# Counting-sort position accumulation shared with GpSimd, attention one-hot construction moved to ScalarE, and reordered ScalarE work in the attention pipeline

A Trainium2 kernel in raw Bass, reviewed for correctness before it was run.

## The reference

~~~python
import numpy as np
import jax
import jax.numpy as jnp
def _softmax(x, axis=-1):
    return jax.nn.softmax(x, axis=axis)
def _gelu(x):
    return jax.nn.gelu(x, approximate=True)
def _silu(x):
    return jax.nn.silu(x)
def _sigmoid(x):
    return jax.nn.sigmoid(x)
def _layernorm(x, axis=-1, eps=1e-05):
    m = jnp.mean(x, axis=axis, keepdims=True)
    v = jnp.var(x, axis=axis, keepdims=True)
    return (x - m) / jnp.sqrt(v + eps)
def _scatter_add(tgt, idx, src, axis=0):
    return tgt.at[idx].add(src)
def _segment_sum(src, seg, n):
    return jax.ops.segment_sum(src, seg, n)
kernel_name = 'mk_gnn_preln_d2_gnn_r8_4cc603'
def setup_inputs(seed: int=0):
    np.random.seed(seed)
    _w = jnp.asarray
    def _rec_inputs():
        import jax
        import jax.numpy as jnp
        _gk = jax.random.key(seed)
        x = -0.000202 + 1 * jax.random.normal(jax.random.fold_in(_gk, 1), (6250, 64), jnp.float32)
        _s = jax.random.randint(jax.random.fold_in(_gk, 2), (100000,), 0, 6250, jnp.int32)
        _d = jax.random.randint(jax.random.fold_in(_gk, 3), (100000,), 0, 6250, jnp.int32)
        _loop = jnp.arange(6250, dtype=jnp.int32)
        src = jnp.concatenate([_s, _d, _loop])
        dst = jnp.concatenate([_d, _s, _loop])
        _o = jnp.argsort(dst, stable=True)
        src = src[_o]
        dst = dst[_o]
        edge_attr_16 = 0.000216709 + 1.00012 * jax.random.normal(jax.random.fold_in(_gk, 11), (206250, 16), jnp.float32)
        edge_weight = jax.random.uniform(jax.random.fold_in(_gk, 13), (206250,), jnp.float32, 0.0, 0.999999)
        return (x, src, dst, edge_attr_16, edge_weight)
    x, src, dst, edge_attr_16, edge_weight = _rec_inputs()
    def _L0_gnn_setup():
        import jax, jax.numpy as jnp
        import numpy as np
        N = 12500
        E = 200000
        F_IN = 64
        F_HID = 128
        F_EDGE = 16
        CUTOFF = 5.0
        IN_DIM = 2 * F_IN + F_EDGE + 1
        key = jax.random.key(seed)
        ks = jax.random.split(key, 12)
        def lin(k, fan_in, fan_out):
            bound = 1.0 / np.sqrt(fan_in)
            kw, kb = jax.random.split(k)
            W = jax.random.uniform(kw, (fan_in, fan_out), jnp.float32, -bound, bound)
            b = jax.random.uniform(kb, (fan_out,), jnp.float32, -bound, bound)
            return (W, b)
        x = jax.random.normal(ks[0], (N, F_IN), jnp.float32)
        edge_index = jax.random.randint(ks[1], (2, E), 0, N, jnp.int32)
        edge_weight = jax.random.uniform(ks[2], (E,), jnp.float32)
        edge_attr = jax.random.normal(ks[3], (E, F_EDGE), jnp.float32)
        ew1, eb1 = lin(ks[4], IN_DIM, F_HID)
        ew2, eb2 = lin(ks[5], F_HID, F_HID)
        nw1, nb1 = lin(ks[6], F_IN + F_HID, F_HID)
        nw2, nb2 = lin(ks[7], F_HID, F_IN)
        return {'x': x, 'edge_index': edge_index, 'edge_weight': edge_weight, 'edge_attr': edge_attr, 'ew1': ew1, 'eb1': eb1, 'ew2': ew2, 'eb2': eb2, 'nw1': nw1, 'nb1': nb1, 'nw2': nw2, 'nb2': nb2}
    _L0_gnn_all = _L0_gnn_setup()
    _L0_gnn_in = {k: v for k, v in _L0_gnn_all.items() if k in ('ew1', 'eb1', 'ew2', 'eb2', 'nw1', 'nb1', 'nw2', 'nb2')}
    del _L0_gnn_all
    def _L1_gnn_setup():
        import jax, jax.numpy as jnp
        import numpy as np
        N = 12500
        E = 200000
        IN_DIM = 64
        HID = 32
        HEADS = 4
        OUT_DIM = 64
        NEG_SLOPE = 0.2
        EPS = 1e-16
        def _glorot(key, shape):
            fan_in, fan_out = (shape[0], shape[-1])
            lim = jnp.sqrt(6.0 / (fan_in + fan_out))
            return jax.random.uniform(key, shape, jnp.float32, -lim, lim)
        def _segment_softmax(e, seg, num_segments):
            m = jax.ops.segment_max(e, seg, num_segments=num_segments)
            ex = jnp.exp(e - m[seg])
            s = jax.ops.segment_sum(ex, seg, num_segments=num_segments)
            return ex / (s[seg] + EPS)
        def _gat_layer(x, src, dst, W, a_src, a_dst, b, heads, ch, concat):
            n = x.shape[0]
            h = (x @ W).reshape(n, heads, ch)
            alpha_src = jnp.sum(h * a_src, axis=-1)
            alpha_dst = jnp.sum(h * a_dst, axis=-1)
            e = alpha_src[src] + alpha_dst[dst]
            e = jnp.where(e > 0, e, NEG_SLOPE * e)
            alpha = _segment_softmax(e, dst, n)
            msg = h[src] * alpha[:, :, None]
            out = jax.ops.segment_sum(msg, dst, num_segments=n)
            out = out.reshape(n, heads * ch) if concat else out.mean(axis=1)
            return out + b
        key = jax.random.key(seed)
        ks = jax.random.split(key, 12)
        x = jax.random.normal(ks[0], (N, IN_DIM), jnp.float32)
        edge_index = jax.random.randint(ks[1], (2, E), 0, N, jnp.int32)
        W1 = _glorot(ks[2], (IN_DIM, HEADS * HID))
        a_src1 = _glorot(ks[3], (1, HEADS, HID)) * 0.1
        a_dst1 = _glorot(ks[4], (1, HEADS, HID)) * 0.1
        b1 = jnp.zeros((HEADS * HID,), jnp.float32)
        W2 = _glorot(ks[5], (HEADS * HID, OUT_DIM))
        a_src2 = _glorot(ks[6], (1, 1, OUT_DIM)) * 0.1
        a_dst2 = _glorot(ks[7], (1, 1, OUT_DIM)) * 0.1
        b2 = jnp.zeros((OUT_DIM,), jnp.float32)
        return {'x': x, 'edge_index': edge_index, 'W1': W1, 'a_src1': a_src1, 'a_dst1': a_dst1, 'b1': b1, 'W2': W2, 'a_src2': a_src2, 'a_dst2': a_dst2, 'b2': b2}
    _L1_gnn_all = _L1_gnn_setup()
    _L1_gnn_in = {k: v for k, v in _L1_gnn_all.items() if k in ('W1', 'a_src1', 'a_dst1', 'b1', 'W2', 'a_src2', 'a_dst2', 'b2')}
    del _L1_gnn_all
    return {'x': x, 'src': src, 'dst': dst, 'edge_attr_16': edge_attr_16, 'edge_weight': edge_weight, 'L0_gnn_ew1': _L0_gnn_in['ew1'], 'L0_gnn_eb1': _L0_gnn_in['eb1'], 'L0_gnn_ew2': _L0_gnn_in['ew2'], 'L0_gnn_eb2': _L0_gnn_in['eb2'], 'L0_gnn_nw1': _L0_gnn_in['nw1'], 'L0_gnn_nb1': _L0_gnn_in['nb1'], 'L0_gnn_nw2': _L0_gnn_in['nw2'], 'L0_gnn_nb2': _L0_gnn_in['nb2'], 'L1_gnn_W1': _L1_gnn_in['W1'], 'L1_gnn_a_src1': _L1_gnn_in['a_src1'], 'L1_gnn_a_dst1': _L1_gnn_in['a_dst1'], 'L1_gnn_b1': _L1_gnn_in['b1'], 'L1_gnn_W2': _L1_gnn_in['W2'], 'L1_gnn_a_src2': _L1_gnn_in['a_src2'], 'L1_gnn_a_dst2': _L1_gnn_in['a_dst2'], 'L1_gnn_b2': _L1_gnn_in['b2']}
def reference(x, src, dst, edge_attr_16, edge_weight, L0_gnn_ew1, L0_gnn_eb1, L0_gnn_ew2, L0_gnn_eb2, L0_gnn_nw1, L0_gnn_nb1, L0_gnn_nw2, L0_gnn_nb2, L1_gnn_W1, L1_gnn_a_src1, L1_gnn_a_dst1, L1_gnn_b1, L1_gnn_W2, L1_gnn_a_src2, L1_gnn_a_dst2, L1_gnn_b2):
    import jax
    import jax.numpy as jnp
    def _L0_gnn_ref(x, edge_index, edge_weight, edge_attr, ew1, eb1, ew2, eb2, nw1, nb1, nw2, nb2):
        import jax, jax.numpy as jnp
        import numpy as np
        N = 12500
        E = 200000
        F_IN = 64
        F_HID = 128
        F_EDGE = 16
        CUTOFF = 5.0
        IN_DIM = 2 * F_IN + F_EDGE + 1
        row, col = (edge_index[0], edge_index[1])
        d_raw = (edge_weight / CUTOFF)[:, None]
        edge_input = jnp.concatenate([x[row], x[col], edge_attr, d_raw], axis=-1)
        h = jax.nn.silu(edge_input @ ew1 + eb1)
        m_ij = jax.nn.silu(h @ ew2 + eb2)
        agg = jax.ops.segment_sum(m_ij, row, num_segments=x.shape[0])
        node_in = jnp.concatenate([x, agg], axis=-1)
        upd = jax.nn.silu(node_in @ nw1 + nb1) @ nw2 + nb2
        return x + upd
    def _L1_gnn_ref(x, edge_index, W1, a_src1, a_dst1, b1, W2, a_src2, a_dst2, b2):
        import jax, jax.numpy as jnp
        import numpy as np
        N = 12500
        E = 200000
        IN_DIM = 64
        HID = 32
        HEADS = 4
        OUT_DIM = 64
        NEG_SLOPE = 0.2
        EPS = 1e-16
        def _glorot(key, shape):
            fan_in, fan_out = (shape[0], shape[-1])
            lim = jnp.sqrt(6.0 / (fan_in + fan_out))
            return jax.random.uniform(key, shape, jnp.float32, -lim, lim)
        def _segment_softmax(e, seg, num_segments):
            m = jax.ops.segment_max(e, seg, num_segments=num_segments)
            ex = jnp.exp(e - m[seg])
            s = jax.ops.segment_sum(ex, seg, num_segments=num_segments)
            return ex / (s[seg] + EPS)
        def _gat_layer(x, src, dst, W, a_src, a_dst, b, heads, ch, concat):
            n = x.shape[0]
            h = (x @ W).reshape(n, heads, ch)
            alpha_src = jnp.sum(h * a_src, axis=-1)
            alpha_dst = jnp.sum(h * a_dst, axis=-1)
            e = alpha_src[src] + alpha_dst[dst]
            e = jnp.where(e > 0, e, NEG_SLOPE * e)
            alpha = _segment_softmax(e, dst, n)
            msg = h[src] * alpha[:, :, None]
            out = jax.ops.segment_sum(msg, dst, num_segments=n)
            out = out.reshape(n, heads * ch) if concat else out.mean(axis=1)
            return out + b
        n = x.shape[0]
        loops = jnp.arange(n, dtype=edge_index.dtype)
        src = jnp.concatenate([edge_index[0], loops])
        dst = jnp.concatenate([edge_index[1], loops])
        h = _gat_layer(x, src, dst, W1, a_src1, a_dst1, b1, HEADS, HID, True)
        h = jax.nn.relu(h)
        h = _gat_layer(h, src, dst, W2, a_src2, a_dst2, b2, 1, OUT_DIM, False)
        return h
    edge_index = jnp.stack([src, dst])
    h = jnp.maximum(_layernorm(x, axis=-1), 0.0)
    x = x + _L0_gnn_ref(h, edge_index, edge_weight, edge_attr_16, L0_gnn_ew1, L0_gnn_eb1, L0_gnn_ew2, L0_gnn_eb2, L0_gnn_nw1, L0_gnn_nb1, L0_gnn_nw2, L0_gnn_nb2)
    h = jnp.maximum(_layernorm(x, axis=-1), 0.0)
    x = x + _L1_gnn_ref(h, edge_index, L1_gnn_W1, L1_gnn_a_src1, L1_gnn_a_dst1, L1_gnn_b1, L1_gnn_W2, L1_gnn_a_src2, L1_gnn_a_dst2, L1_gnn_b2)
    return x
_drawn_inputs = setup_inputs
def setup_inputs(seed=0):
    import zlib
    import numpy as np
    out = dict(_drawn_inputs(seed))
    spreads = {'L1_gnn_b1': (0.0, 0.1), 'L1_gnn_b2': (0.0, 0.1)}
    factors = {'edge_attr_16': 3.194,
     'edge_weight': 200.0,
     'L0_gnn_nb1': 6.772,
     'L1_gnn_a_src1': 22.065,
     'L1_gnn_a_dst1': 200.0,
     'L1_gnn_a_src2': 200.0,
     'L1_gnn_a_dst2': 200.0}
    for name, (base, spread) in spreads.items():
        noise = np.random.default_rng([zlib.crc32(name.encode()), seed]).standard_normal(out[name].shape)
        drawn = base * np.exp(spread * noise) if base else spread * noise
        out[name] = jnp.asarray(drawn.astype(out[name].dtype))
    for name, factor in factors.items():
        out[name] = (out[name] * factor).astype(out[name].dtype)
    return out
~~~

## The kernel before

This version passed the check below.

Parts that the change does not touch are left out, as marked.

~~~python
import concourse.bass as bass
from concourse import mybir
from contextlib import ExitStack, contextmanager
F32 = mybir.dt.float32
BF16 = mybir.dt.bfloat16
I32 = mybir.dt.int32
ALU = mybir.AluOpType
ACT = mybir.ActivationFunctionType
AX = mybir.AxisListType
P = 128
N_NODES, N_EDGES = 6250, 206250
F_IN, F_HID, F_EDGE, CUTOFF = 64, 128, 16, 5.0
HEADS, CH, OUT_DIM, SLOPE = 4, 32, 64, 0.2
NT = -(-N_NODES // P)
NB = NT + 1
LANE_BITS = 7
COLS = -(-N_EDGES // P // 52) * 52
U = 4
GE = P * U
GE_BITS = 9
GROUPS = (N_EDGES + NT * (GE - 1)) // GE + 1
ROW_GROUPS = GROUPS + 2
BATCH = 26
REC = F_EDGE + 4
KX = F_IN + REC
BIG = float(2 ** 100)
PEEL = 8
UNROLL = 4
CODE = 16
CODE_WORDS = CODE // 2
SLOTS = 8
MAX_STEPS, LOGIT_STEPS = 10, 4
N_WEIGHTS = 19
LAYERS = ((HEADS, CH), (1, OUT_DIM))
LINEAR = COLS * P
def part_words(heads):
    return -(-3 * heads // 2)
def row_words(heads, ch):
    return part_words(heads) + heads * (ch + 1)
class Group:
# ... lines 41 to 76 left out
class Chain:
# ... lines 78 to 83 left out
    @contextmanager
    def loop(self, times, per):
        first = self.count
        with self.eng.Fori(0, times) as i:
# ... lines 88 to 91 left out
def gnn_kernel(nc, x, src, dst, dst_next, attr, ew, ew1, eb1, ew2, eb2, nw1, nb1, nw2, nb2,
               W1, a_src1, a_dst1, b1, W2, a_src2, a_dst2, b2, out):
    ctx = ExitStack()
    with ctx:
        def sb(name, shape, dt=F32):
            return ctx.enter_context(nc.sbuf_tensor(name, shape, dt))[tuple(slice(None) for _ in shape)]
        def pb(name):
            return ctx.enter_context(nc.psum_tensor(name, [P, 512], F32))[:, :]
        def sem(name):
            return ctx.enter_context(nc.semaphore(name))
        def dram(name, shape, dt=F32):
            return nc.dram_tensor(name, shape, dt, kind="Internal").ap()
# ... lines 104 to 164 left out
        ARENA = 22900
        arena = sb("arena", [P, ARENA])
        def carve(start, shape, dt=F32):
# ... lines 168 to 171 left out
            v = arena[:, start:start + words]
            assert start + words <= ARENA, (start, shape)
            if dt != F32:
                v = v.bitcast(dt)
# ... lines 176 to 178 left out
        at = 0
        src_i, at = carve(at, [COLS], I32)
        dst_i, at = carve(at, [COLS], I32)
        weight, at = carve(at, [COLS])
        bucket, at = carve(at, [COLS])
        lane_s, at = carve(at, [COLS])
        edge_d, at = carve(at, [COLS, 2])
        pos_s, at = carve(at, [COLS], I32)
        pos_d, at = carve(at, [COLS], I32)
        pos_f, at = carve(at, [COLS])
        hit, at = carve(at, [COLS])
        rank, at = carve(at, [COLS])
        dst_c, at = carve(at, [COLS], I32)
        attr_in = [None, None]
        rec_out = [None, None]
        rec2_out = [sb(f"rec2_out{k}", [P, BATCH, 2]) for k in range(2)]
        where = [sb(f"where{k}", [P, BATCH], I32) for k in range(2)]
        for k in range(2):
            rec_out[k], at = carve(at, [BATCH, REC])
            attr_in[k], at = carve(at, [BATCH, F_EDGE])
        FILL = 227
        assert ROW_GROUPS * GE % (P * FILL) == 0
        blank_s = acc[:, 0:FILL * REC].rearrange("p (r w) -> p r w", w=REC)
        blank_d = acc[:, FILL * REC:FILL * REC + U * 2].rearrange("p (r w) -> p r w", w=2)
        at = 0
        own_parts, at = carve(at, [NT, 3, F_HID], BF16)
        xg, at = carve(at, [4, U, KX])
        hot, at = carve(at, [4, U, P], BF16)
        hot_f, at = carve(at, [4, U, P])
        hot_t, at = carve(at, [2, GE], BF16)
        x_t, at = carve(at, [2, GE])
        mid_e, at = carve(at, [2, GE])
        msg, at = carve(at, [2, U, F_HID])
        lane_e, at = carve(at, [2, U], BF16)
        at = 0
        a_hot, at = carve(at, [SLOTS, U, P], BF16)
        a_hot_f, at = carve(at, [4, U, P])
        turned, at = carve(at, [SLOTS, 2, GE], BF16)
        lane_int, at = carve(at, [4, U], I32)
        lane_bits, at = carve(at, [4, U, CODE], I32)
        ids, at = carve(at, [SLOTS, U, 2])
        a_lane, at = carve(at, [4, U], BF16)
        logit, at = carve(at, [4, U * HEADS])
        logit2, at = carve(at, [4, U * HEADS])
        part_max, at = carve(at, [4, HEADS])
        new_max, at = carve(at, [4, HEADS])
        new_shift, at = carve(at, [4, HEADS])
        shrink, at = carve(at, [SLOTS, HEADS])
        left, at = carve(at, [4, HEADS])
        look, at = carve(at, [4, 3 * 2 * HEADS], BF16)
        g_rows, at = carve(at, [SLOTS, U * (CODE_WORDS + row_words(*LAYERS[0]))])
        g_msg, at = carve(at, [4, U * (F_HID + HEADS)])
        ps_all = ctx.enter_context(nc.psum_tensor("ps_all", [P, 8 * 512], F32))[:, :]
        ps = [ps_all[:, 512 * n:512 * (n + 1)] for n in range(8)]
# ... lines 233 to 251 left out
        def _(sp):
# ... lines 253 to 308 left out
            for n, (heads, ch) in enumerate(LAYERS):
# ... lines 310 to 315 left out
                def load_ids(of):
# ... lines 317 to 321 left out
                    if g.back(SLOTS).exists():
                        sp.wait_ge(S("a_lane_ready"), g.back(SLOTS).done(2))
                        sp.sem_inc(S("sp_go"), 1)
                        sp.wait_ge(S(f"gathered_{r}"), g.back(SLOTS).uses(SLOTS, 16 * U))
# ... lines 326 to 334 left out
        def _(pool):
# ... lines 336 to 346 left out
            pool.iota(group_no, [[1, ROW_GROUPS]], base=0, channel_multiplier=0,
                      allow_small_or_imprecise_dtypes=True).then_inc(S("const1"), 1)
            pool.iota(lane_no, [[0, CODE]], base=0, channel_multiplier=1).then_inc(S("const1"), 1)
            pool.memset(blank_s, 0.0).then_inc(S("blank0"), 1)
            pool.memset(blank_d, 0.0).then_inc(S("blank0"), 1)
# ... lines 352 to 358 left out
            def tile_inputs(ready, count, name, sources, transposed, before=0):
                pool.wait_ge(S(ready), count)
                def copy(of):
# ... lines 362 to 366 left out
                    at = 0
                    for rows, width in sources:
                        pool.tensor_copy(tile_in[:, g.slot(2), at:at + width],
                                         rows[:, bass.ds(g.at, 1), 0:width].rearrange("p a f -> p (a f)")
                                         ).then_inc(S(name), 1)
                        at += width
                pipelined(pool, NT, 0, copy, before)
            pool.wait_ge(S("pick0"), 2)
            for n, (heads, _) in enumerate(LAYERS):
                for part in range(3):
                    pool.affine_select(out=picks[n], in_=picks[n], compare_op=ALU.not_equal, fill=1.0,
                                       base=-CODE - heads * part, pattern=[[-1, heads], [0, P]],
                                       channel_multiplier=1).then_inc(S("picks_ready"), 1)
                    pool.wait_ge(S("picks_ready"), 3 * n + part + 1)
            fills = ROW_GROUPS * GE // (P * FILL)
            pool.wait_ge(S("blank_s_out"), 16 * fills)
            with pool.Fori(0, COLS // BATCH // 2) as i:
                for k in range(2):
                    pool.wait_ge(S("staged_s"), 2 * i + k + 1)
                    pool.sem_inc(S("pool_go"), 1)
                    for c in range(BATCH):
                        pool.indirect_dma_start(
                            rec_s, bass.IndirectOffsetOnAxis(ap=where[k][:, c:c + 1], axis=0),
                            rec_out[k][:, c, :], None).then_inc(S(f"sorted_s_slot{k}"), 16)
            for k in range(2):
                pool.wait_ge(S(f"sorted_s_slot{k}"), 16 * COLS // 2)
            pool.sem_inc(S("sorted_s"), 1)
            pool.wait_ge(S("pos_ready_d"), 1)
            in_order = pool.value_load(is_sorted[0:1, 0:1], min_val=0, max_val=1)
            with pool.If(in_order):
                pool.dma_start(rec_d[0:LINEAR, :].rearrange("(p j) w -> p (j w)", p=P),
                               edge_d.rearrange("p j w -> p (j w)")).then_inc(S("copied_d"), 16)
                pool.wait_ge(S("copied_d"), 16)
            with pool.Else():
                def scatter_d(i):
                    for k in range(2):
# ... lines 403 to 416 left out
                for k in range(2):
                    pool.wait_ge(S(f"sorted_d_slot{k}"), 16 * COLS // 2)
            pool.wait_ge(S("blank_d_out"), 16)
            pool.sem_inc(S("sorted_d"), 1)
# ... lines 421 to 438 left out
            for n, (heads, ch) in enumerate(LAYERS):
# ... lines 440 to 444 left out
                def gather_rows(of):
# ... lines 446 to 449 left out
                    if g.back(SLOTS).exists():
                        pool.wait_ge(S("msg_ready"), g.back(SLOTS).done())
                        pool.wait_ge(S("turned"), g.back(SLOTS).done())
                    pool.wait_ge(S(f"ids_in_{r}"), g.uses(SLOTS, 16))
                    pool.sem_inc(S("pool_go"), 1)
# ... lines 455 to 461 left out
        def _(act):
# ... lines 463 to 465 left out
            def stage(i):
                for k in range(2):
# ... lines 468 to 472 left out
                    act.activation(rec[:, :, F_EDGE + 1], lane_s[:, cols], ACT.Copy).then_inc(S("staging"), 1)
                    act.activation(rec[:, :, F_EDGE + 2].bitcast(I32), dst_c[:, cols], ACT.Copy).then_inc(S("staging"), 1)
                    act.activation(where[k], pos_s[:, cols], ACT.Copy).then_inc(S("staging"), 1)
                    act.wait_ge(S(f"attr_in{k}"), 16 * i + 16)
# ... lines 477 to 493 left out
            def edge_mlp(of):
# ... lines 495 to 501 left out
                if g is not None:
                    act.wait_ge(S("hot_ready"), g.done())
                    if g.back(4).exists():
                        act.wait_ge(S("summed"), g.back(4).done())
                    act.activation(hot_f[:, g.slot(4)], hot[:, g.slot(4)], ACT.Copy).then_inc(S("hot_f_ready"), 1)
                    act.wait_ge(S("hidden1"), g.done())
                    if g.back(2).exists():
# ... lines 509 to 534 left out
            for n, (heads, ch) in enumerate(LAYERS):
                width = heads * ch
                k_in = F_IN if n == 0 else F_HID
                def gat_tiles(of):
                    g = of(0)
                    if g is not None:
                        act.wait_ge(S("gat_t"), g.done())
                        if g.back(2).exists():
                            act.wait_ge(S("gat_mm"), g.back(2).done())
                        act.activation(tile_t[0:k_in, g.slot(2), 0, :], ps[g.slot(2)][0:k_in, 0:P], ACT.Copy).then_inc(S("gat_tt"), 1)
                pipelined(act, NT, 0, gat_tiles, n * NT)
                def attend(of):
                    g = of(5)
                    if g is not None:
                        act.wait_ge(S("max_step"), g.done(MAX_STEPS))
                        if g.back(SLOTS).exists():
                            act.wait_ge(S("a_shrunk"), g.back(SLOTS).done())
                        act.activation(shrink[:, g.slot(SLOTS), 0:heads], left[:, g.slot(4), 0:heads], ACT.Exp
                                       ).then_inc(S("shrink_ready"), 1)
                    g = of(1)
                    if g is not None:
                        act.wait_ge(S("turned"), g.done())
                        if g.back(SLOTS).exists():
                            act.wait_ge(S("looked_up"), g.back(SLOTS).done())
                            act.wait_ge(S(f"shown{(heads - 1) // 2}"), g.back(SLOTS).done())
                        bank = ps[(4, 7)[g.slot(2)]].bitcast(BF16)
                        act.activation(turned[0:CODE + 3 * heads, g.slot(SLOTS), 1, :], bank[0:CODE + 3 * heads, GE:2 * GE], ACT.Copy
                                       ).then_inc(S("turned_copied"), 1)
                        act.activation(turned[:, g.slot(SLOTS), 0, :], bank[:, 0:GE], ACT.Copy).then_inc(S("turned_copied"), 1)
                    g = of(6)
                    if g is not None:
                        if g.back(4).exists():
                            act.wait_ge(S("a_summed"), g.back(4).done())
                        act.activation(a_hot_f[:, g.slot(4)], a_hot[:, g.slot(SLOTS)], ACT.Copy).then_inc(S("a_hot_f_ready"), 1)
                        act.wait_ge(S("logit_step"), g.done(LOGIT_STEPS))
                        m = g_msg[:, g.slot(4), 0:U * (width + heads)].rearrange("p (u h c) -> p u h c", u=U, h=heads)
                        act.activation(m[:, :, :, ch], logit[:, g.slot(4), 0:U * heads].rearrange("p (u h) -> p u h", u=U), ACT.Exp
                                       ).then_inc(S("exp_ready"), 1)
                attention_pipeline(act, 6, attend, n)
        @block.tensor
        def _(pe):
            pe.wait_ge(S("const1"), 5)
            pe.wait_ge(S("lane_code_ready"), 1)
            pe.transpose(ps[5][:, 0:P], lane_code, ident).then_inc(S("lane_code_t"), 1)
            for k in range(2):
                pe.wait_ge(S("counts_ready"), k + 1)
                pe.matmul(ps[7][:, 0:NB], lower, counts, start=True, stop=True)
                pe.matmul(ps[7][:, 256:256 + NB], ones, counts, start=True, stop=True).then_inc(S("prefix_ready"), 1)
            pe.wait_ge(S("falls_ready"), 1)
            pe.matmul(ps[6][:, 0:1], ones, falls, start=True, stop=True).then_inc(S("falls_summed"), 1)
# ... lines 585 to 683 left out
            for n, (heads, ch) in enumerate(LAYERS):
                row, width = row_words(heads, ch), heads * ch
                k_in = F_IN if n == 0 else F_HID
                def gat_tiles(of):
# ... lines 688 to 694 left out
                    if g is not None:
                        pe.wait_ge(S("gat_tt"), g.done())
                        if g.back(2).exists():
                            pe.wait_ge(S("gat_copied"), g.back(2).done())
                        pe.matmul(ps[2 + g.slot(2)][:, 0:width], tile_t[0:k_in, g.slot(2), 0, :], gat_w[n], start=True, stop=True).then_inc(S("gat_mm"), 1)
                pipelined(pe, NT, 1, gat_tiles, n * NT)
                step = CODE_WORDS + row
                pe.wait_ge(S("table_ready"), n + 1)
                pe.wait_ge(S("codes_in"), 1)
                def attend(of):
                    g = of(1)
                    if g is not None:
                        r = g.slot(SLOTS)
                        bank = ps[(4, 7)[g.slot(2)]].bitcast(BF16)
                        if g.back(2).exists():
                            pe.wait_ge(S("turned_copied"), g.back(2).done(2))
                        pe.wait_ge(S("a_hot_ready"), g.done())
                        for u in range(U):
                            pe.transpose(bank[:, u * P:(u + 1) * P], a_hot[:, r, u, :], ident_b)
                        pe.wait_ge(S("code_ready"), g.done(2))
                        pe.wait_ge(S(f"gathered_{r}"), g.uses(SLOTS, 16 * U))
                        for u in range(U):
                            mm = pe.transpose(bank[:, GE + u * P:GE + (u + 1) * P],
                                              g_rows[:, r, u * step:u * step + P // 2].bitcast(BF16), ident_b)
                        mm.then_inc(S("turned"), 1)
                    g = of(5)
                    if g is not None:
                        pe.wait_ge(S("max_step"), g.done(MAX_STEPS))
                        if g.back(1).exists():
                            pe.wait_ge(S("logit_step"), g.back(1).done(LOGIT_STEPS))
                        lk = look[:, g.slot(4), 0:6 * heads].rearrange("p (k w) -> p k w", k=3)
                        for u in range(U):
# ... lines 727 to 731 left out
                    if g is not None:
                        out_w = width + heads
                        pe.wait_ge(S("a_hot_f_ready"), g.done())
                        pe.wait_ge(S("msg_ready"), g.done())
                        if g.back(1).exists():
# ... lines 737 to 756 left out
        def _(dve):
# ... lines 758 to 779 left out
            for order, (name, key, lane, pos) in enumerate((("s", src_i, lane_s, pos_s), ("d", dst_i, None, pos_d))):
                dve.wait_ge(S("src_in" if order == 0 else "dst_in"), 16)
                link(dve.tensor_scalar(rank.bitcast(I32), key, LANE_BITS, None, ALU.arith_shift_right))
                link(dve.tensor_copy(bucket, rank.bitcast(I32)))
# ... lines 784 to 788 left out
                else:
                    dve.wait_ge(S("next_in"), 16)
                    link(dve.tensor_tensor(hit, key, pos_d, ALU.is_gt))
                    link(dve.tensor_reduce(falls, hit, op=ALU.add, axis=AX.X))
                    dve.sem_inc(S("falls_ready"), 1)
                with link.loop(NB, 1) as b:
                    link(dve.tensor_scalar(hit, bucket, lanes[:, bass.ds(b, 1)], None, ALU.is_equal, ALU.add,
                                           accum_out=counts[:, bass.ds(b, 1)]))
                dve.sem_inc(S("counts_ready"), 1)
                dve.wait_ge(S("prefix_ready"), order + 1)
                link(dve.tensor_copy(total, ps[7][:, 256:256 + NB]))
                link(dve.tensor_scalar(n_groups_i, ps[7][:, 256:256 + NB], float(GE - 1), None, ALU.add))
                link(dve.tensor_scalar(n_groups_i, n_groups_i, GE_BITS, None, ALU.arith_shift_right))
                link(dve.tensor_copy(n_groups, n_groups_i))
                link(dve.tensor_tensor_scan(first_group, n_groups, zero.broadcast_to([P, NB]), 0.0, ALU.add, ALU.add))
                link(dve.tensor_tensor(first_group, first_group, n_groups, ALU.subtract))
                if name == "s":
                    link(dve.scalar_tensor_tensor(base, first_group, float(GE), ps[7][:, 0:NB], ALU.mult, ALU.add))
                else:
                    link(dve.tensor_tensor_scan(base, total, zero.broadcast_to([P, NB]), 0.0, ALU.add, ALU.add))
                    link(dve.tensor_tensor(base, base, total, ALU.subtract))
                    link(dve.tensor_tensor(base, base, ps[7][:, 0:NB], ALU.add))
                link(dve.tensor_scalar(base, base, -1.0, None, ALU.add))
                link(dve.memset(pos_f, 0.0))
                with link.loop(NB, 4) as b:
                    no = lanes[:, bass.ds(b, 1)]
                    link(dve.tensor_scalar(hit, bucket, no, None, ALU.is_equal))
                    link(dve.tensor_tensor_scan(rank, hit, zero.broadcast_to([P, COLS]), base[:, bass.ds(b, 1)], ALU.add, ALU.add))
                    link(dve.scalar_tensor_tensor(rank, bucket, no, rank, ALU.is_equal, ALU.mult))
                    link(dve.tensor_tensor(pos_f, pos_f, rank, ALU.add))
                link(dve.tensor_copy(pos, pos_f))
                if name == "s":
                    dve.wait_ge(S("dst_in"), 16)
                    link(dve.tensor_scalar(dst_c, dst_i, float(NT * P - 1), None, ALU.min))
                else:
                    link(dve.tensor_copy(edge_d[:, :, 0], dst_i))
                    link(dve.tensor_scalar(edge_d[:, :, 1].bitcast(I32), src_i, float(NT * P - 1), None, ALU.min))
                    dve.wait_ge(S("falls_summed"), 1)
                    link(dve.tensor_scalar(is_sorted, ps[6][0:1, 0:1], 0.0, None, ALU.is_equal))
                dve.sem_inc(S(f"pos_ready_{name}"), 1)
                link(dve.memset(bucket_f, 0.0))
                with link.loop(NT - 1, 1) as b:
                    link(dve.scalar_tensor_tensor(bucket_f, group_no, first_group[:, bass.ds(b + 1, 1)], bucket_f, ALU.is_ge, ALU.add))
                link(dve.tensor_copy(bucket_of[order][0:1, 0:ROW_GROUPS], bucket_f[0:1, :]))
                if name == "d":
                    link(dve.tensor_scalar(first_node, bucket_f, float(P), None, ALU.mult))
                    link(dve.scalar_tensor_tensor(gap, n_groups, -float(GE), total, ALU.mult, ALU.add))
                    link(dve.tensor_scalar(start_f, group_no, float(GE), None, ALU.mult))
                    with link.loop(NT - 1, 2) as b:
                        link(dve.tensor_scalar(term, group_no, first_group[:, bass.ds(b + 1, 1)], gap[:, bass.ds(b, 1)], ALU.is_ge, ALU.mult))
                        link(dve.tensor_tensor(start_f, start_f, term, ALU.add))
                    link(dve.tensor_scalar(start_f, start_f, float(LINEAR), None, ALU.min))
# ... lines 841 to 883 left out
            def edge_mlp(of):
                g = of(5)
                if g is not None:
# ... lines 887 to 890 left out
                    to = agg[:, bass.ds(b, 1), :].rearrange("p a f -> p (a f)")
                    dve.tensor_tensor(to, to, ps[6 + g.slot(2)][:, 0:F_HID], ALU.add).then_inc(S("added"), 1)
                g = of(0)
                if g is not None:
# ... lines 895 to 901 left out
                    dve.tensor_tensor(hot[:, r], lanes_b.unsqueeze(1).broadcast_to([P, U, P]),
                                      lane_e[:, g.slot(2), :].unsqueeze(2).broadcast_to([P, U, P]), ALU.is_equal).then_inc(S("hot_ready"), 1)
                g = of(1)
                if g is not None:
# ... lines 906 to 914 left out
            def node_mlp(of):
                g = of(2)
                if g is not None:
                    dve.wait_ge(S("node_out"), g.done())
                    dve.tensor_tensor(xs[:, g.at, :], xs[:, g.at, :], ps[4 + g.slot(2)][:, 0:F_IN], ALU.add).then_inc(S("node_added"), 1)
            pipelined(dve, NT, 2, node_mlp)
            dve.wait_ge(S("node_added"), NT)
            layer_norm(1)
            dve.sem_inc(S("gat_in"), 1)
            for n, (heads, ch) in enumerate(LAYERS):
# ... lines 925 to 936 left out
                def gat_tiles(of):
                    g = of(1)
                    if g is not None:
                        dve.wait_ge(S("gat_mm"), g.done())
                        dve.tensor_copy(tb[:, g.at, at_f:row], ps[2 + g.slot(2)][:, 0:width]).then_inc(S("gat_copied"), 1)
                pipelined(dve, NT, 1, gat_tiles, n * NT)
                dve.wait_ge(S("gat_copied"), NT * (n + 1))
                for vec, to in ((att_s[n], a_s), (att_d[n], a_d)):
                    link(dve.tensor_tensor(plain, tb[:, :, at_f:row], vec.unsqueeze(1).broadcast_to([P, NT, width]), ALU.mult))
                    for h in range(heads):
                        link(dve.tensor_reduce(to[:, :, h], plain[:, :, h * ch:(h + 1) * ch], op=ALU.add, axis=AX.X))
                link(dve.memset(tb[:, :, 0:at_s], 0.0))
                link(dve.tensor_copy(tb[:, :, at_s:at_f], a_s))
                for value, to in ((a_s, tb_parts), (a_d, dp)):
                    link(dve.tensor_copy(rs, value))
                    for part in range(3):
                        link(dve.tensor_copy(to[:, :, part, :], rs))
                        if part < 2:
                            link(dve.tensor_tensor(rs, rs, to[:, :, part, :], ALU.subtract))
                link(dve.tensor_tensor(sh, a_s, a_d, ALU.add))
                link(dve.scalar_tensor_tensor(sh, sh, SLOPE, sh, ALU.mult, ALU.max))
                for h in range(heads):
                    link(dve.tensor_copy(ac[:, :, h, 0:ch], tb[:, :, at_f + h * ch:at_f + (h + 1) * ch]))
                link(dve.memset(ac[:, :, :, ch:ch + 1], 1.0))
                dve.sem_inc(S("table_ready"), 1)
                step = CODE_WORDS + row
                buckets = Buckets(dve, mybir.EngineType.DVE, 1, SLOTS, 2 * SLOTS)
                def one_hots(g):
                    if g is None:
                        return
                    r = g.slot(SLOTS)
                    codes = g_rows[:, r, 0:U * step].bitcast(BF16).rearrange("p (u w) -> p u w", u=U)
                    bits = lane_bits[:, g.slot(4)]
                    first = first_node[:, bass.ds(g.at, 1)]
                    dve.wait_ge(S(f"ids_in_{r}"), g.uses(SLOTS, 16))
                    dve.tensor_scalar(lane_int[:, g.slot(4), :], ids[:, r, :, 0], first, None, ALU.subtract).then_inc(S("a_lane_ready"), 1)
                    dve.tensor_scalar(a_lane[:, g.slot(4), :], ids[:, r, :, 0], first, None, ALU.subtract).then_inc(S("a_lane_ready"), 1)
                    yield
                    dve.wait_ge(S("a_lane_ready"), g.done(2))
                    dve.tensor_tensor(bits, lane_int[:, g.slot(4), :].unsqueeze(2).broadcast_to([P, U, CODE]),
                                      bit_masks.unsqueeze(1).broadcast_to([P, U, CODE]), ALU.bitwise_and).then_inc(S("bits_ready"), 1)
                    yield
                    if g.back(SLOTS).exists():
                        dve.wait_ge(S("a_hot_f_ready"), g.back(SLOTS).done())
                    dve.tensor_tensor(a_hot[:, r], lanes_b.unsqueeze(1).broadcast_to([P, U, P]),
                                      a_lane[:, g.slot(4), :].unsqueeze(2).broadcast_to([P, U, P]), ALU.is_equal
                                      ).then_inc(S("a_hot_ready"), 1)
                    dve.wait_ge(S("bits_ready"), g.done())
                    dve.tensor_scalar(codes[:, :, 0:CODE // 2], bits[:, :, 0:CODE // 2], 0.0, -BIG, ALU.is_equal, ALU.mult
                                      ).then_inc(S("code_ready"), 1)
                    dve.tensor_scalar(codes[:, :, CODE // 2:CODE], bits[:, :, CODE // 2:], 0.0, -BIG, ALU.not_equal, ALU.mult
                                      ).then_inc(S("code_ready"), 1)
                def largest_shares(g):
                    if g is None:
                        return
                    if heads == 1:
                        dve.wait_ge(S("shown0"), g.done())
                        dve.tensor_reduce(part_max[:, g.slot(4), 0:1], ps[g.slot(2)], op=ALU.max, axis=AX.X).then_inc(S("max_taken0"), 1)
                        return
                    for pair in range(heads // 2):
                        dve.wait_ge(S(f"shown{pair}"), g.done())
                        dve.tensor_reduce(part_max[:, g.slot(4), 2 * pair:2 * pair + 2],
                                          ps_all[:, pair * 1024:(pair + 1) * 1024].rearrange("p (h e) -> p h e", h=2),
                                          op=ALU.max, axis=AX.X).then_inc(S(f"max_taken{pair}"), 1)
                        yield
                def new_shifts(g):
                    if g is None:
                        return
# ... lines 1005 to 1015 left out
                    if g.back(4).exists():
                        dve.wait_ge(S("looked_up"), g.back(4).done())
                        dve.wait_ge(S("shrink_ready"), g.back(4).done())
                    dve.tensor_scalar(lk[:, :, 0:heads], parts_here, 1.0, None, ALU.mult).then_inc(small, 1)
                    dve.wait_ge(S(f"max_taken{(heads - 1) // 2}"), g.done())
                    dve.tensor_tensor(nm, part_max[:, r, 0:heads], dst_share, ALU.add).then_inc(small, 1)
                    yield
                    after(2)
                    dve.scalar_tensor_tensor(nm, nm, SLOPE, nm, ALU.mult, ALU.max).then_inc(small, 1)
                    yield
                    after(3)
                    dve.tensor_tensor(ns, nm, here, ALU.max).then_inc(small, 1)
                    yield
                    after(4)
                    dve.tensor_tensor(lf, here, ns, ALU.subtract).then_inc(small, 1)
                    dve.tensor_copy(lk[:, 0, heads:], ns).then_inc(small, 1)
                    yield
                    after(6)
                    dve.tensor_scalar(here, ns, 1.0, None, ALU.mult).then_inc(small, 1)
                    dve.tensor_tensor(nm, ns, lk[:, 0, heads:], ALU.subtract).then_inc(small, 1)
                    yield
                    after(8)
                    dve.tensor_copy(lk[:, 1, heads:], nm).then_inc(small, 1)
                    yield
                    after(9)
                    dve.tensor_tensor(lk[:, 2, heads:], nm, lk[:, 1, heads:], ALU.subtract).then_inc(small, 1)
                def logits(g):
                    if g is None:
                        return
                    small = S("logit_step")
                    def after(k):
                        dve.wait_ge(small, g.back(1).done(LOGIT_STEPS) + k)
                    r = g.slot(4)
                    rows = g_rows[:, g.slot(SLOTS), 0:U * step].rearrange("p (u w) -> p u w", u=U)[:, :, CODE_WORDS:]
# ... lines 1050 to 1052 left out
                    dve.wait_ge(S("looked_up"), g.done())
                    dve.tensor_tensor(l2, rows[:, :, at_s:at_f], found[:, :, 0:heads], ALU.add).then_inc(small, 1)
                    yield
                    if g.back(4).exists():
                        dve.wait_ge(S("exp_ready"), g.back(4).done())
                    after(1)
                    dve.scalar_tensor_tensor(lg, l2, SLOPE, l2, ALU.mult, ALU.max).then_inc(small, 1)
                    yield
                    after(2)
                    dve.tensor_tensor(l2, lg, found[:, :, heads:], ALU.subtract).then_inc(small, 1)
                    yield
                    after(3)
                    dve.tensor_scalar(lg, l2, 0.0, None, ALU.min).then_inc(small, 1)
                def messages(g):
                    if g is None:
                        return
                    rows = g_rows[:, g.slot(SLOTS), 0:U * step].rearrange("p (u w) -> p u w", u=U)[:, :, CODE_WORDS:]
                    m = g_msg[:, g.slot(4), 0:U * (width + heads)].rearrange("p (u h c) -> p u h c", u=U, h=heads)
                    dve.wait_ge(S("exp_ready"), g.done())
                    dve.tensor_tensor(m[:, :, :, 0:ch], rows[:, :, at_f:row].rearrange("p u (h c) -> p u h c", h=heads),
                                      m[:, :, :, ch:ch + 1].broadcast_to([P, U, heads, ch]), ALU.mult).then_inc(S("msg_ready"), 1)
                def sums(g):
                    if g is None:
                        return
                    b = buckets.of(g)
                    to = ac[:, bass.ds(b, 1), :, :].rearrange("p a h c -> p (a h) c")
                    if g.back(1).exists():
                        dve.wait_ge(S("a_added"), g.back(1).done())
                    dve.wait_ge(S("shrink_ready"), g.done())
                    dve.tensor_tensor(to, to, shrink[:, g.slot(SLOTS), 0:heads].unsqueeze(2).broadcast_to([P, heads, ch + 1]), ALU.mult
                                      ).then_inc(S("a_shrunk"), 1)
                    yield
                    dve.wait_ge(S("a_summed"), g.done())
                    dve.wait_ge(S("a_shrunk"), g.done())
                    dve.tensor_tensor(to, to, ps[6][:, 0:width + heads].rearrange("p (h c) -> p h c", h=heads), ALU.add
                                      ).then_inc(S("a_added"), 1)
                def attend(of):
                    hot, large, shifts = one_hots(of(0)), largest_shares(of(3)), new_shifts(of(4))
                    logs, adds = logits(of(6)), sums(of(8))
                    for part in (shifts, hot, logs, shifts, adds, logs, shifts, hot, logs, shifts, adds, logs,
                                 large, shifts, large, shifts):
                        next(part, None)
                    messages(of(6))
                    for part in (shifts, hot, shifts):
                        next(part, None)
                attention_pipeline(dve, 8, attend, n, buckets.load)
                dve.wait_ge(S("a_added"), GROUPS * (n + 1))
                link(dve.tensor_scalar(rs, ac[:, :, :, ch], 1e-16, None, ALU.add))
                link(dve.reciprocal(rs, rs))
                res = tab[:, 0:NT * width].rearrange("p (t f) -> p t f", t=NT)
                for h in range(heads):
                    link(dve.tensor_tensor(res[:, :, h * ch:(h + 1) * ch], ac[:, :, h, 0:ch],
                                           rs[:, :, h:h + 1].broadcast_to([P, NT, ch]), ALU.mult))
                link(dve.tensor_tensor(res, res, gat_b[n].unsqueeze(1).broadcast_to([P, NT, width]), ALU.add))
                if n == 0:
                    link(dve.tensor_scalar(plain, res, 0.0, None, ALU.max))
                    dve.sem_inc(S("gat_in"), 1)
                else:
                    link(dve.tensor_tensor(hs, xs, res, ALU.add))
                    dve.sem_inc(S("out_ready"), 1)
_INS = ["x", "src", "dst", "dst_next", "edge_attr_16", "edge_weight", "L0_gnn_ew1", "L0_gnn_eb1", "L0_gnn_ew2",
        "L0_gnn_eb2", "L0_gnn_nw1", "L0_gnn_nb1", "L0_gnn_nw2", "L0_gnn_nb2", "L1_gnn_W1",
        "L1_gnn_a_src1", "L1_gnn_a_dst1", "L1_gnn_b1", "L1_gnn_W2", "L1_gnn_a_src2",
        "L1_gnn_a_dst2", "L1_gnn_b2"]
def kernel(**inputs):
# ... lines 1118 to 1126 left out
    for name in _INS:
# ... lines 1128 to 1135 left out
        args.append(nc.dram_tensor(f"in_{name}", a.shape, mybir.dt.from_np(a.dtype), kind="ExternalInput").ap())
    args.append(nc.dram_tensor("out_0", (NT * P, F_IN), F32, kind="ExternalOutput").ap())
# ... lines 1138 to 1141 left out
~~~

## The change

The change takes load off VectorE in two phases. In the source-order sort, VectorE produces each bucket's places into two alternating buffers and GpSimd adds them into `pos_f`. In attention, ScalarE builds the bf16 one-hot as `relu(1 - (lane - l)^2)` from a per-edge negative lane, while VectorE keeps the lane bits and codes. The exponential of the logits moves earlier in ScalarE's trip so that messages can start sooner.

~~~diff
--- before.py
+++ after.py
@@ -188,8 +188,9 @@
         pos_f, at = carve(at, [COLS])
         hit, at = carve(at, [COLS])
         rank, at = carve(at, [COLS])
         dst_c, at = carve(at, [COLS], I32)
+        places = [rank, dst_c.bitcast(F32)]
         attr_in = [None, None]
         rec_out = [None, None]
         rec2_out = [sb(f"rec2_out{k}", [P, BATCH, 2]) for k in range(2)]
         where = [sb(f"where{k}", [P, BATCH], I32) for k in range(2)]
@@ -216,9 +217,10 @@
         turned, at = carve(at, [SLOTS, 2, GE], BF16)
         lane_int, at = carve(at, [4, U], I32)
         lane_bits, at = carve(at, [4, U, CODE], I32)
         ids, at = carve(at, [SLOTS, U, 2])
-        a_lane, at = carve(at, [4, U], BF16)
+        neg_lane, at = carve(at, [4, U])
+        lane_gap, at = carve(at, [2, U, P], BF16)
         logit, at = carve(at, [4, U * HEADS])
         logit2, at = carve(at, [4, U * HEADS])
         part_max, at = carve(at, [4, HEADS])
         new_max, at = carve(at, [4, HEADS])
@@ -377,8 +379,15 @@
                     pool.affine_select(out=picks[n], in_=picks[n], compare_op=ALU.not_equal, fill=1.0,
                                        base=-CODE - heads * part, pattern=[[-1, heads], [0, P]],
                                        channel_multiplier=1).then_inc(S("picks_ready"), 1)
                     pool.wait_ge(S("picks_ready"), 3 * n + part + 1)
+            assert NB % 2 == 0
+            pool.sem_inc(S("places_added"), 2)
+            with pool.Fori(0, NB // 2) as pair:
+                for k in range(2):
+                    pool.wait_ge(S("places_ready"), 2 * pair + k + 1)
+                    pool.wait_ge(S("places_added"), 2 * pair + k + 2)
+                    pool.tensor_tensor(pos_f, pos_f, places[k], ALU.add).then_inc(S("places_added"), 1)
             fills = ROW_GROUPS * GE // (P * FILL)
             pool.wait_ge(S("blank_s_out"), 16 * fills)
             with pool.Fori(0, COLS // BATCH // 2) as i:
                 for k in range(2):
@@ -550,8 +559,28 @@
                         if g.back(SLOTS).exists():
                             act.wait_ge(S("a_shrunk"), g.back(SLOTS).done())
                         act.activation(shrink[:, g.slot(SLOTS), 0:heads], left[:, g.slot(4), 0:heads], ACT.Exp
                                        ).then_inc(S("shrink_ready"), 1)
+                    g = of(0)
+                    if g is not None:
+                        act.wait_ge(S("a_lane_ready"), g.done(2))
+                        if g.back(2).exists():
+                            act.wait_ge(S("a_hot_ready"), g.back(2).done())
+                        for u in range(U):
+                            act.activation(lane_gap[:, g.slot(2), u, :], lanes_b, ACT.Square, bias=neg_lane[:, g.slot(4), u:u + 1]
+                                           ).then_inc(S("lane_gap_ready"), 1)
+                        if g.back(SLOTS).exists():
+                            act.wait_ge(S("turned"), g.back(SLOTS).done())
+                            act.wait_ge(S("a_hot_f_ready"), g.back(SLOTS).done())
+                        act.wait_ge(S("lane_gap_ready"), g.done(U))
+                        act.activation(a_hot[:, g.slot(SLOTS)], lane_gap[:, g.slot(2)], ACT.Relu, scale=-1.0, bias=1.0
+                                       ).then_inc(S("a_hot_ready"), 1)
+                    g = of(6)
+                    if g is not None:
+                        act.wait_ge(S("logit_step"), g.done(LOGIT_STEPS))
+                        m = g_msg[:, g.slot(4), 0:U * (width + heads)].rearrange("p (u h c) -> p u h c", u=U, h=heads)
+                        act.activation(m[:, :, :, ch], logit[:, g.slot(4), 0:U * heads].rearrange("p (u h) -> p u h", u=U), ACT.Exp
+                                       ).then_inc(S("exp_ready"), 1)
                     g = of(1)
                     if g is not None:
                         act.wait_ge(S("turned"), g.done())
                         if g.back(SLOTS).exists():
@@ -565,12 +594,8 @@
                     if g is not None:
                         if g.back(4).exists():
                             act.wait_ge(S("a_summed"), g.back(4).done())
                         act.activation(a_hot_f[:, g.slot(4)], a_hot[:, g.slot(SLOTS)], ACT.Copy).then_inc(S("a_hot_f_ready"), 1)
-                        act.wait_ge(S("logit_step"), g.done(LOGIT_STEPS))
-                        m = g_msg[:, g.slot(4), 0:U * (width + heads)].rearrange("p (u h c) -> p u h c", u=U, h=heads)
-                        act.activation(m[:, :, :, ch], logit[:, g.slot(4), 0:U * heads].rearrange("p (u h) -> p u h", u=U), ACT.Exp
-                                       ).then_inc(S("exp_ready"), 1)
                 attention_pipeline(act, 6, attend, n)
         @block.tensor
         def _(pe):
             pe.wait_ge(S("const1"), 5)
@@ -809,14 +834,25 @@
                     link(dve.tensor_tensor(base, base, total, ALU.subtract))
                     link(dve.tensor_tensor(base, base, ps[7][:, 0:NB], ALU.add))
                 link(dve.tensor_scalar(base, base, -1.0, None, ALU.add))
                 link(dve.memset(pos_f, 0.0))
-                with link.loop(NB, 4) as b:
-                    no = lanes[:, bass.ds(b, 1)]
-                    link(dve.tensor_scalar(hit, bucket, no, None, ALU.is_equal))
-                    link(dve.tensor_tensor_scan(rank, hit, zero.broadcast_to([P, COLS]), base[:, bass.ds(b, 1)], ALU.add, ALU.add))
-                    link(dve.scalar_tensor_tensor(rank, bucket, no, rank, ALU.is_equal, ALU.mult))
-                    link(dve.tensor_tensor(pos_f, pos_f, rank, ALU.add))
+                if name == "s":
+                    with link.loop(NB // 2, 6) as pair:
+                        for k in range(2):
+                            no = lanes[:, bass.ds(2 * pair + k, 1)]
+                            link(dve.tensor_scalar(hit, bucket, no, None, ALU.is_equal))
+                            dve.wait_ge(S("places_added"), 2 * pair + k + 1)
+                            link(dve.tensor_tensor_scan(places[k], hit, zero.broadcast_to([P, COLS]), base[:, bass.ds(2 * pair + k, 1)], ALU.add, ALU.add))
+                            link(dve.scalar_tensor_tensor(places[k], bucket, no, places[k], ALU.is_equal, ALU.mult))
+                            dve.sem_inc(S("places_ready"), 1)
+                    dve.wait_ge(S("places_added"), NB + 2)
+                else:
+                    with link.loop(NB, 4) as b:
+                        no = lanes[:, bass.ds(b, 1)]
+                        link(dve.tensor_scalar(hit, bucket, no, None, ALU.is_equal))
+                        link(dve.tensor_tensor_scan(rank, hit, zero.broadcast_to([P, COLS]), base[:, bass.ds(b, 1)], ALU.add, ALU.add))
+                        link(dve.scalar_tensor_tensor(rank, bucket, no, rank, ALU.is_equal, ALU.mult))
+                        link(dve.tensor_tensor(pos_f, pos_f, rank, ALU.add))
                 link(dve.tensor_copy(pos, pos_f))
                 if name == "s":
                     dve.wait_ge(S("dst_in"), 16)
                     link(dve.tensor_scalar(dst_c, dst_i, float(NT * P - 1), None, ALU.min))
@@ -960,28 +996,27 @@
                 link(dve.memset(ac[:, :, :, ch:ch + 1], 1.0))
                 dve.sem_inc(S("table_ready"), 1)
                 step = CODE_WORDS + row
                 buckets = Buckets(dve, mybir.EngineType.DVE, 1, SLOTS, 2 * SLOTS)
-                def one_hots(g):
+                def edge_codes(g):
                     if g is None:
                         return
                     r = g.slot(SLOTS)
                     codes = g_rows[:, r, 0:U * step].bitcast(BF16).rearrange("p (u w) -> p u w", u=U)
                     bits = lane_bits[:, g.slot(4)]
                     first = first_node[:, bass.ds(g.at, 1)]
                     dve.wait_ge(S(f"ids_in_{r}"), g.uses(SLOTS, 16))
                     dve.tensor_scalar(lane_int[:, g.slot(4), :], ids[:, r, :, 0], first, None, ALU.subtract).then_inc(S("a_lane_ready"), 1)
-                    dve.tensor_scalar(a_lane[:, g.slot(4), :], ids[:, r, :, 0], first, None, ALU.subtract).then_inc(S("a_lane_ready"), 1)
+                    if g.back(4).exists():
+                        dve.wait_ge(S("a_hot_ready"), g.back(4).done())
+                    dve.tensor_scalar(neg_lane[:, g.slot(4), :], ids[:, r, :, 0], -1.0, first, ALU.mult, ALU.add).then_inc(S("a_lane_ready"), 1)
                     yield
                     dve.wait_ge(S("a_lane_ready"), g.done(2))
                     dve.tensor_tensor(bits, lane_int[:, g.slot(4), :].unsqueeze(2).broadcast_to([P, U, CODE]),
                                       bit_masks.unsqueeze(1).broadcast_to([P, U, CODE]), ALU.bitwise_and).then_inc(S("bits_ready"), 1)
                     yield
                     if g.back(SLOTS).exists():
-                        dve.wait_ge(S("a_hot_f_ready"), g.back(SLOTS).done())
-                    dve.tensor_tensor(a_hot[:, r], lanes_b.unsqueeze(1).broadcast_to([P, U, P]),
-                                      a_lane[:, g.slot(4), :].unsqueeze(2).broadcast_to([P, U, P]), ALU.is_equal
-                                      ).then_inc(S("a_hot_ready"), 1)
+                        dve.wait_ge(S("turned"), g.back(SLOTS).done())
                     dve.wait_ge(S("bits_ready"), g.done())
                     dve.tensor_scalar(codes[:, :, 0:CODE // 2], bits[:, :, 0:CODE // 2], 0.0, -BIG, ALU.is_equal, ALU.mult
                                       ).then_inc(S("code_ready"), 1)
                     dve.tensor_scalar(codes[:, :, CODE // 2:CODE], bits[:, :, CODE // 2:], 0.0, -BIG, ALU.not_equal, ALU.mult
@@ -1086,15 +1121,15 @@
                     dve.wait_ge(S("a_shrunk"), g.done())
                     dve.tensor_tensor(to, to, ps[6][:, 0:width + heads].rearrange("p (h c) -> p h c", h=heads), ALU.add
                                       ).then_inc(S("a_added"), 1)
                 def attend(of):
-                    hot, large, shifts = one_hots(of(0)), largest_shares(of(3)), new_shifts(of(4))
+                    codes, large, shifts = edge_codes(of(0)), largest_shares(of(3)), new_shifts(of(4))
                     logs, adds = logits(of(6)), sums(of(8))
-                    for part in (shifts, hot, logs, shifts, adds, logs, shifts, hot, logs, shifts, adds, logs,
+                    for part in (shifts, codes, logs, shifts, adds, logs, shifts, codes, logs, shifts, adds, logs,
                                  large, shifts, large, shifts):
                         next(part, None)
                     messages(of(6))
-                    for part in (shifts, hot, shifts):
+                    for part in (shifts, codes, shifts):
                         next(part, None)
                 attention_pipeline(dve, 8, attend, n, buckets.load)
                 dve.wait_ge(S("a_added"), GROUPS * (n + 1))
                 link(dve.tensor_scalar(rs, ac[:, :, :, ch], 1e-16, None, ALU.add))
~~~

## The check

The check is the build for the chip, then a run in the instruction-level simulator with its race detector on. The run must end, and the outputs must be finite and agree with the reference within bounds. The ways it can end:

A. it passes
B. a data race: two accesses to the same memory (SBUF, PSUM or DRAM) that nothing orders, a PSUM bank conflict among them
C. a semaphore race: a wait that different increments can meet, or an increment or clear that is not ordered with a wait and can change what the wait sees
D. deadlock or hang: instructions wait on each other for ever, whether the build finds the cycle, the simulator stops, or the run times out
E. NaN or inf turns up in an output or on the way
F. wrong values: finite, but they differ from the reference by more than the check allows
G. a read of memory that was never written or still holds another tile's data, or an access out of bounds
H. the build refuses the kernel: no space, an operand or instruction that the hardware rules do not allow, or a check of the builder such as low-precision accumulation
I. the chip stops the program with an error

## The review, before the run

**Places ring.** NT is 49 and NB is 50, so `NB // 2` trips of two cover every bucket. For bucket j, VectorE waits `places_added >= j+1`. `pool.sem_inc(S("places_added"), 2)` meets j = 0 and 1; j = 2 needs 3, which is add 0 complete, so `places[0]` is free.

GpSimd waits `places_ready >= j+1` and `places_added >= j+2`, so each in-place add on `pos_f` follows the previous one. The final value is 2 + 50 = 52, and VectorE waits `NB + 2` before `tensor_copy(pos, pos_f)`. That wait also covers the `dst_c` clamp and the second pass, which reuses `pos_f` and `rank`.

`link` must wait for completion before the bare `sem_inc`. The old `link(...falls...)` followed by `sem_inc("falls_ready")` relies on the same thing. `loop(NB // 2, 6)` matches six links per trip. The `memset` of `pos_f` is linked before the first `places_ready`.

`dst_c` holds nothing before its clamp. All sums stay below 2^24, so fp32 is exact. GpSimd enters this loop before its scatter and needs nothing from later VectorE work, provided the unseen producer of `pick0` runs early.

**One-hot values.** `neg_lane` is `first - id`, exact in fp32. `lanes_b` holds 0 to 127, exact in bf16. The gap is an integer squared: 0 gives relu 1, and anything at or above 1 gives 0. Bf16 rounding never takes a square of at least 1 below 1. Blank or neighbouring-bucket ids give gaps of at most about 4e7, which are finite.

**One-hot buffers.**
- `neg_lane` (4 slots): VectorE waits `a_hot_ready` of g-4. That Relu waited `lane_gap_ready` at `g.done(U)`, so all four Squares had read.
- `lane_gap` (2 slots): ScalarE waits `a_hot_ready` of g-2 before overwriting, and `lane_gap_ready` before reading.
- `a_hot` (8 slots): the readers are the PE transposes and the `a_hot_f` copy. Both `turned` and `a_hot_f_ready` of g-8 are waited for.
- `a_hot_f` reads `a_hot` at `of(6)` with no direct wait, but ScalarE already waited `turned(g)` at `of(1)`, and PE waited `a_hot_ready(g)`.
- `codes`: only the PE transposes read these bytes, so `turned` of g-8 is the right wait.
- `ids`: both VectorE readers still increment `a_lane_ready`, so `done(2)` holds.
- Arena: attention now ends near word 16112 of 22900.

**Moved Exp, the place that deserves the least trust.** The write to `m[:, :, :, ch]` now comes before the `a_summed` wait of g-4 that used to guard `g_msg`. Let g = t-6. In VectorE trip t the second `adds` step waits `a_summed(t-8)`, which is group g-2. The fourth `logs` step comes after it in the part list. ScalarE waits `logit_step` at `done(LOGIT_STEPS)`, so PE's read of g-4 is ordered before the Exp. At g = 4 this is trip 10 and `a_summed(2)`. Layer 1 starts only after VectorE waits for all `a_added`.

**Deadlock.** ScalarE trip t now needs `a_lane_ready(t)`, an early step of VectorE trip t. That step needs `a_hot_ready(t-4)`, `looked_up(t-8)` and `shrink_ready(t-8)`, all older. The Exp needs the `logs` steps of VectorE trip t, hence `looked_up(t-6)` and `a_summed(t-8)` from earlier PE trips. Those need ScalarE trips no later than t-1. `turned_copied(t-1)`, now behind the Exp, is not needed before the last `logs` step. The order of PE's hidden steps is only partly visible, but the old code already made ScalarE trip t wait on this `logs` step.

**Build.** Three more semaphores are needed, the highest new count being 4·904 = 3616. Immediate bias 1.0 on Relu and the mix of an immediate and a pointer in `tensor_scalar` look ordinary. No PSUM access moves to GpSimd.

Chances: A 85, B 4, C 2, D 3, E 0.5, F 2, G 0.5, H 2.5, I 0.5.

Forecast: A

## The result

The version passed the check.

## Which parts matter

Each of these was run through the same check:

- the change without its part at lines 554 to 572 (from `g = of(1)`) of the kernel before: deadlocked ("DeadlockException: Deadlock detected! / simulate(): machine quiescent with 29 timeline(s) still parked — deadlock: /   core 0 I-15135: parked on DeviceAcquire { device: Engine { engine: Activation, component: WAIT_STAGE }, role: OTHER, parts: DeviceParts { mask: 65535, mode: 0 } }")

## Why

The full change passed. One run with a part left out also decides something.

**Who makes `a_hot`.** That run removed the ScalarE block inserted before `g = of(1)` and put the Exp back in its old place. VectorE no longer writes `a_hot`, so no instruction increments `a_hot_ready` any more.

In PE's code, `pe.wait_ge(S("a_hot_ready"), g.done())` stands before the transposes and before `mm.then_inc(S("turned"), 1)`. In ScalarE's code, `act.wait_ge(S("turned"), g.done())` opens the `of(1)` block. ScalarE therefore waits for PE, and PE waits for an increment that nothing makes. The tool line shows Activation parked in its wait stage, which fits, but it names no semaphore. The printed code shows no other source of `a_hot_ready`, and the run agrees with that. It does not test the Exp move on its own.

**One-hot buffers.**
- `neg_lane` has four slots. VectorE waits `a_hot_ready` of `g.back(4)`. The Relu that raises it comes after `act.wait_ge(S("lane_gap_ready"), g.done(U))`, so all four Squares have read the slot by then. Without the wait the order would rest on `largest_shares`, which in the trip before waits for `shown0` of the same group; that covers the Squares if PE makes `shown0` after its wait for `a_hot_ready` of that group (PE's lines for it are not printed, and this was not run).
- `lane_gap` has two slots, and the `back(2)` wait on `a_hot_ready` covers the Relu that read the slot.
- `a_hot` has eight slots and two readers. The Relu waits for both, `turned` and `a_hot_f_ready` of `g.back(SLOTS)`.
- In the printed code the code columns of `g_rows` have no reader but PE's transposes, so `turned` is the wait that covers them.

**One-hot values.** Lanes and ids are small integers, exact in fp32. The squared gap is 0 or at least 1, and rounding to bf16 keeps that true. `scale=-1.0, bias=1.0` under Relu then gives 1 or 0.

**Places ring.** NB is 50. For bucket j, VectorE waits `places_added` at j+1 before writing `places[j % 2]`, and GpSimd waits j+2 before adding. With the seed of 2, bucket 2 needs 3, which is add 0 complete. That add was the last reader of `places[0]`. The same number orders add 1 after add 0 on `pos_f`.

The last add brings the count to 52, and `dve.wait_ge(S("places_added"), NB + 2)` asks for exactly that. A seed of 1 would leave GpSimd's first wait for 2 unmet for ever. A final wait of `NB + 1` would let `tensor_copy(pos, pos_f)` overlap the last add (neither run).

**The moved Exp.** It writes into `g_msg` slot g % 4 ahead of the `a_summed` wait of `g.back(4)` that used to precede it. The order now goes through VectorE. The Exp waits `logit_step` for all four steps of group g, which VectorE issues in trip t = g+6.

One trip earlier, `sums` handled group t-9 = g-3, and its second step waited `a_summed` for g-3. That is past g-4, so PE has finished with the slot. In trip t itself, the second `adds` step also waits for g-2 before the fourth `logs` step.

A deeper `sums` stage would use up this margin. At `of(10)` `sums` would cover g-4 only through the list order inside the trip, and at `of(11)` `sums` would no longer cover it (not run). The first `logits` step also waits `looked_up` of g, and PE's program order may give a second path, but the stage of PE's summing is not printed.

**Not settled.** The places ring and the Exp move were not run separately. `link`, `pipelined` and `attention_pipeline` are not printed, so completion before the bare `sem_inc`, and the mapping of `of(k)` to group t-k, are read from how they are used and from the pass.

## On a chip

The one-hot needs ScalarE's `Square`, after rounding to bf16, to be 0 or negligible at 0 and at least 1 at every other gap, and Relu to come out as 1 and 0; the Trainium skill's "ScalarE: Activation LUTs" lists both at a 1 ULP table budget but does not state those values, and no chip run is shown. That page also counts about 2.7 µs for each switch to a different table set. It does not say whether `Square` shares a set with `Exp`, so the speed of the alternation is open too.

## The review in hindsight

The forecast of A was right. The step that decided it was tracing the Exp's lost `a_summed` wait through another engine: "ScalarE waits `logit_step` at `done(LOGIT_STEPS)`, so PE's read of g-4 is ordered before the Exp."

That proof is sound but leans on more than it needs. It uses the place of the second `adds` step before the fourth `logs` step in the part list. VectorE had already waited `a_summed` for g-3 in the trip before, so the order holds whatever the sequence inside the trip.

The counts for the places ring, 2 + 50 = 52 with buffer 0 free at 3, and the check of both readers of `a_hot`, closed the other two main risks. The review treated the one-hot block as the new producer throughout, which agrees with the deadlock seen when that block was left out.

## What to carry to other kernels

When work moves to another engine, check that its semaphore still has a producer: with the new producer left out, the run here deadlocked. When an instruction moves ahead of a wait that guarded its output, look for an order through other engines and count it in groups, since it depends on pipeline depths that a later edit may change. For a ring seeded with an initial increment, write out the first reuse and the final wait with numbers.
